# A change to a kernel

A Trainium2 kernel in Tile for eight cores. Each change is traced through the code before it is run; then its result is given, and at the end why.

## The inputs

From the reference program:

~~~python
kernel_name = 'mk_seq_preln_d2_jaxref_r8_01507e'
~~~

The reference program's inputs, by name, type and shape, before any split over the cores:

~~~text
L0_attn_x: bfloat16 [4, 512, 256]
L0_attn_Wq: bfloat16 [256, 2048]
L0_attn_bq: bfloat16 [2048]
L0_attn_Wk: bfloat16 [256, 2048]
L0_attn_bk: bfloat16 [2048]
L0_attn_Wv: bfloat16 [256, 2048]
L0_attn_bv: bfloat16 [2048]
L0_attn_Wo: bfloat16 [2048, 256]
L0_attn_bo: bfloat16 [256]
L0_ffn_w_router: bfloat16 [256, 8]
L0_ffn_w_fc: bfloat16 [8, 256, 256]
L0_ffn_w_proj: bfloat16 [8, 256, 256]
L1_attn_w_qkv: bfloat16 [256, 768]
L1_attn_w_out: bfloat16 [256, 256]
L1_ffn_gate_w: bfloat16 [256, 16]
L1_ffn_w1: bfloat16 [16, 256, 176]
L1_ffn_w3: bfloat16 [16, 256, 176]
L1_ffn_w2: bfloat16 [16, 176, 256]
~~~

## The kernel

This version passes the check below.

~~~python
from concourse import bass, mybir
from concourse.libnrt import CoreAddress, get_dma_mask_from_physical, logical_to_physical_core_id
BF = mybir.dt.bfloat16
F16 = mybir.dt.float16
F32 = mybir.dt.float32
ET = mybir.EngineType
AF = mybir.ActivationFunctionType
ALU = mybir.AluOpType
P = 128
AB = ("core_a", "core_b")
def input_shard_spec():
    return {
        "L0_attn_x": (AB, None, None),
        "L0_attn_Wk": (None, "hbm"),
        "L0_attn_bk": ("hbm",),
        "L0_attn_Wv": (None, "hbm"),
        "L0_attn_bv": ("hbm",),
        "L0_attn_Wo": ("hbm", None),
        "L1_attn_w_out": ("hbm", None),
    }
def route(arm, rank):
    base = arm.logical - arm.logical % 8
    me = logical_to_physical_core_id(arm.logical, 0)
    to = logical_to_physical_core_id(base + rank, 0)
    addr = CoreAddress.from_physical(to)
    return dict(pid=addr.pnc, routing_id=addr.rid, dma_engine_mask=get_dma_mask_from_physical(me, to))
class Kernel:
    def __init__(self, tc, ins, out):
        self.tc, self.nc, self.ins, self.out = tc, tc.nc, ins, out
    def run(self):
        tc = self.tc
        with (
            tc.sbuf_pool(name="const", bufs=1) as const,
            tc.sbuf_pool(name="work", bufs=2) as work,
            tc.psum_pool(name="psum", bufs=1) as psum,
        ):
            self.const, self.work, self.psum = const, work, psum
            with tc.manual_schedule():
                self.body()
    def ps(self, tag="p", dt=F32):
        n = {"a": 2, "p": 3, "o": 2, "t": 1}[tag]
        return self.psum.tile([P, 512 if dt == F32 else 1024], dt, name="ps_" + tag, tag=tag, bufs=n)
    def loads(self):
        nc, const, ins = self.nc, self.const, self.ins
        self.half = half = nc.partition_id() % 2
        c = lambda name, shape, dt=BF: const.tile(shape, dt, name=name)
        x = ins["L0_attn_x"]
        self.x_all = x_all = c("x_all", [P, 4, 256])
        xr = x[0].rearrange("(a p) c -> p a c", p=P)
        for a in range(2):
            nc.sync.dma_start(out=x_all[:, 2 * a:2 * a + 2, :], in_=xr[:, 2 * a:2 * a + 2, :])
        self.brow = brow = c("brow", [32, P])
        nc.scalar.dma_start(out=brow[0:16, :], in_=ins["L0_attn_bq"][:].rearrange("(s p) -> s p", p=P))
        nc.scalar.dma_start(out=brow[16:24, :], in_=ins["L0_attn_bk"][:].rearrange("(s p) -> s p", p=P))
        nc.scalar.dma_start(out=brow[24:32, :], in_=ins["L0_attn_bv"][:].rearrange("(s p) -> s p", p=P))
        self.wk = wk = c("wk", [P, 2, 1024])
        self.wv = wv = c("wv", [P, 2, 1024])
        self.wq = wq = c("wq", [P, 2, 2048])
        wqr = ins["L0_attn_Wq"][:, :].rearrange("(k p) n -> p k n", p=P)
        nc.sync.dma_start(out=wk[:], in_=ins["L0_attn_Wk"][:, :].rearrange("(k p) n -> p k n", p=P))
        for i in range(2):
            nc.sync.dma_start(out=wq[:, :, i * 1024:(i + 1) * 1024], in_=wqr[:, :, i * 1024:(i + 1) * 1024])
        nc.sync.dma_start(out=wv[:], in_=ins["L0_attn_Wv"][:, :].rearrange("(k p) n -> p k n", p=P))
        self.bo = bo = c("bo", [P, 256])
        nc.sync.dma_start(out=bo[:], in_=ins["L0_attn_bo"][:].unsqueeze(0).to_broadcast([P, 256]))
        self.wo = wo = c("wo", [P, 8, 256])
        nc.sync.dma_start(out=wo[:], in_=ins["L0_attn_Wo"][:, :].rearrange("(h p) n -> p h n", p=P))
        wr0b = c("wr0b", [P, 2, 8])
        nc.sync.dma_start(out=wr0b[:], in_=ins["L0_ffn_w_router"][:, :].rearrange("(k p) e -> p k e", p=P))
        wr1b = c("wr1b", [P, 2, 16])
        nc.sync.dma_start(out=wr1b[:], in_=ins["L1_ffn_gate_w"][:, :].rearrange("(k p) e -> p k e", p=P))
        self.wrb = {"wr0": wr0b, "wr1": wr1b}
        self.wfc = wfc = c("wfc", [P, 8, 2, 256])
        self.wpj = wpj = c("wpj", [P, 8, 2, 256])
        for e in range(0, 8, 4):
            nc.sync.dma_start(out=wfc[:, e:e + 4], in_=ins["L0_ffn_w_fc"][e:e + 4].rearrange("e (k p) d -> p e k d", p=P))
            nc.sync.dma_start(out=wpj[:, e:e + 4], in_=ins["L0_ffn_w_proj"][e:e + 4].rearrange("e (k p) d -> p e k d", p=P))
        self.wqkv = wqkv = c("wqkv", [P, 2, 3, P])
        w1src = ins["L1_attn_w_qkv"][:, :].rearrange("(k p) n -> p k n", p=P)
        for j in range(3):
            nc.sync.dma_start(out=wqkv[:, :, j, :], in_=w1src[:, :, bass.ds(half * 128 + j * 256, 128)])
        self.wout = wout = c("wout", [P, 256])
        nc.sync.dma_start(out=wout[:], in_=ins["L1_attn_w_out"][:, :])
        self.w1 = w1 = c("w1", [P, 2, 16, 176])
        self.w3 = w3 = c("w3", [P, 2, 16, 176])
        self.w2 = w2 = c("w2", [P, 22, 256])
        self.load_w13(0)
    def load_w13(self, part):
        nc, ins = self.nc, self.ins
        e = 8 * part
        if part:
            for w in (self.w1, self.w3):
                nc.gpsimd.memset(w[:, :, e, 0:1], 0.0)
        for k in range(2):
            for w, n in ((self.w1, "L1_ffn_w1"), (self.w3, "L1_ffn_w3")):
                nc.sync.dma_start(out=w[:, k, e:e + 8, :], in_=ins[n][e:e + 8].rearrange("e (k p) d -> k p e d", p=P)[k])
    def load_w2(self):
        nc, const, ins, w2 = self.nc, self.const, self.ins, self.w2
        nc.gpsimd.memset(w2[:, 0:22:11, 0:1], 0.0)
        w2r = ins["L1_ffn_w2"][:, :, :].rearrange("e i c -> (e i) c").rearrange("(g n t) c -> g n t c", g=2, t=11)
        for G in range(2):
            nc.sync.dma_start(out=w2[:, 11 * G:11 * G + 11, :], in_=w2r[G])
    def consts(self):
        nc, const = self.nc, self.const
        c = lambda name, shape, dt=BF: const.tile(shape, dt, name=name)
        nc.scalar.preload_act_table_set("exp_and_others")
        g = nc.gpsimd
        self.mhalf = mhalf = c("mhalf", [P, 4], F32)
        g.memset(mhalf[:], -0.5)
        self.ident = ident = c("ident", [P, P], F16)
        self.identb = identb = c("identb", [32, 32], BF)
        self.ident32 = ident32 = c("ident32", [P, P], F32)
        for t, n in ((ident, P), (identb, 32), (ident32, P)):
            g.memset(t[:], 1.0)
            g.affine_select(out=t[:], in_=t[:], pattern=[[-1, n]], compare_op=ALU.is_equal, fill=0.0, base=0, channel_multiplier=1)
        self.v = v = c("v", [P, 4, 8, 130], F16)
        g.memset(v[:, :, :, 128:130], 1.0)
        self.v1 = v1 = c("v1", [P, 4, 8, 18], F16)
        g.memset(v1[:], 1.0)
        self.warm = warm = c("warm", [P, 512], BF)
        g.memset(warm[:], 0.0)
    def late_consts(self):
        nc, const, g = self.nc, self.const, self.nc.gpsimd
        c = lambda name, shape, dt=BF: const.tile(shape, dt, name=name)
        self.sel = sel = c("sel", [16, 2 * P], F16)
        g.memset(sel[:], 0.5)
        g.affine_select(out=sel[:], in_=sel[:], pattern=[[1, 2 * P]], compare_op=ALU.is_ge, fill=0.0, base=0, channel_multiplier=-16)
        g.affine_select(out=sel[:], in_=sel[:], pattern=[[-1, 2 * P]], compare_op=ALU.is_ge, fill=0.0, base=15, channel_multiplier=16)
        self.xb = xb = c("xb", [P, 2, 256], F32)
        for j in range(2):
            g.tensor_tensor(out=xb[:, j:j + 1, :], in0=self.x_all[:, bass.ds(self.half + 2 * j, 1), :], in1=self.bo[:].unsqueeze(1), op=ALU.add)
    def stats(self, src, n=1):
        nc, work = self.nc, self.work
        n = len(src)
        st = work.tile([P, n, 6], F32, name="st", tag="st%d" % n)
        mv = work.tile([P, n, 2], F32, name="mv", tag="mv%d" % n)
        rs = work.tile([P, n], F32, name="rs", tag="rs%d" % n)
        for b in range(n):
            nc.vector.bn_stats(out=st[:, b, :], in_=src[b])
            nc.vector.bn_aggr(out=mv[:, b, :], in_=st[:, b, :])
        nc.vector.tensor_scalar(out=rs[:], in0=mv[:, :, 1], scalar1=1e-5, scalar2=None, op0=ALU.add)
        nc.gpsimd.tensor_tensor(out=rs[:], in0=rs[:], in1=self.mhalf[:, 0:n], op=ALU.pow)
        return mv, rs
    def norm(self, out, src, mv, rs, b=0):
        self.nc.vector.tensor_scalar(out=out, in0=src, scalar1=mv[:, b, 0:1], scalar2=rs[:, b:b + 1], op0=ALU.subtract, op1=ALU.mult)
    def send(self, dst, src_of, sem):
        tc, cc = self.tc, self.cc
        for arm in tc.SwitchCoreId([ET.Pool], n=128):
            r = arm.logical % 8
            cc.remote_dma(dst, src_of(1 - r % 2), remote_sem=sem, **route(arm, r ^ 1))
        cc.wait_inc(sem, 16, acquire=[dst])
    def start(self):
        nc, const, work = self.nc, self.const, self.work
        x_all = self.x_all
        for i in range(14):
            pw = self.ps("p")
            nc.tensor.matmul(pw[:], lhsT=self.warm[:, 0:P], rhs=self.warm[:], start=True, stop=True)
        mv, rs = self.stats([x_all[:, b, :] for b in range(4)])
        xn = const.tile([P, 4, 256], F16, name="xn0")
        for b in range(4):
            self.norm(xn[:, b, :], x_all[:, b, :], mv, rs, b)
        pb = self.ps("t", BF)
        nc.tensor.transpose(pb[:, 0:32], self.brow[:], self.identb[:])
        self.bT = bT = const.tile([P, 32], F32, name="bT")
        nc.scalar.copy(bT[:], pb[:, 0:32])
        self.xT = xT = const.tile([P, 2, 512], F16, name="xT")
        for k in range(2):
            pt = self.ps("o", F16)
            for b in range(4):
                nc.tensor.transpose(pt[:, b * P:(b + 1) * P], xn[:, b, k * P:(k + 1) * P], self.ident[:])
            (nc.vector.tensor_copy if k == 0 else nc.scalar.copy)(xT[:, k, :], pt[:, 0:512])
        self.xq = xq = const.tile([P, 2, 256], F16, name="xq")
        nc.vector.tensor_copy(xq[:], xT[:, :, bass.ds(self.half * 256, 256)])
        self.kT = const.tile([P, 8, 512], F16, name="kT")
        self.qT = const.tile([P, 8, 512], F16, name="qT")
        for h in range(0, 8, 2):
            self.proj_k(h, 0)
        qv = self.qT[:].rearrange("p h (t s) -> p h t s", s=16)
        for sp in range(8):
            ps = self.ps(("p", "a", "o")[sp % 3])
            for i in range(2):
                s = 2 * sp + i
                for k in range(2):
                    nc.tensor.matmul(ps[:, i * 256:(i + 1) * 256], lhsT=self.wq[:, k, s * P:(s + 1) * P], rhs=xq[:, k, :], start=k == 0, stop=k == 1)
            for i in range(2):
                s = 2 * sp + i
                src = ps[:, i * 256:(i + 1) * 256].rearrange("p (h t) -> p h t", h=8)
                if i == 0:
                    nc.vector.tensor_scalar(out=qv[:, :, :, s], in0=src, scalar1=bT[:, s:s + 1], scalar2=None, op0=ALU.add)
                else:
                    nc.scalar.activation(qv[:, :, :, s], src, AF.Identity, bias=bT[:, s:s + 1])
        for n in range(2):
            for tb in range(2):
                self.proj_v(tb, n)
    def proj_k(self, h, j):
        nc = self.nc
        ps = self.ps("p")
        tok = slice(j * 256, (j + 1) * 256)
        for i in range(2):
            for k in range(2):
                nc.tensor.matmul(ps[:, i * 256:(i + 1) * 256], lhsT=self.wk[:, k, (h + i) * P:(h + i + 1) * P], rhs=self.xT[:, k, tok], start=k == 0, stop=k == 1)
        nc.vector.tensor_scalar(out=self.kT[:, h, tok], in0=ps[:, 0:256], scalar1=self.bT[:, 16 + h:17 + h], scalar2=None, op0=ALU.add)
        nc.scalar.activation(self.kT[:, h + 1, tok], ps[:, 256:512], AF.Identity, bias=self.bT[:, 17 + h:18 + h])
    def proj_v(self, tb, n):
        nc = self.nc
        ps = self.ps("p")
        for k in range(2):
            nc.tensor.matmul(ps[:], lhsT=self.xT[:, k, tb * P:(tb + 1) * P], rhs=self.wv[:, k, n * 512:(n + 1) * 512], start=k == 0, stop=k == 1)
        dst = self.v[:, tb, n * 4:(n + 1) * 4, 0:128]
        src = ps[:].rearrange("p (h d) -> p h d", h=4)
        (nc.vector.tensor_copy if tb % 2 == 0 else nc.scalar.copy)(dst, src)
    COLS = (((0, 0, 0, 256), (1, 128, 256, 128)), ((0, 0, 0, 256), (1, 0, 256, 256), (2, 0, 512, 256), (3, 128, 768, 128)))
    def exps(self, j, mm, scale):
        nc, work = self.nc, self.work
        pt = work.tile([P, 896], BF, name="pT", tag="pT", bufs=6)
        cols = self.COLS[j]
        for g in range(0, len(cols), 2):
            ps = self.ps("a")
            c0 = cols[g][2]
            c = 0
            for kb, q0, off, n in cols[g:g + 2]:
                mm(ps[:, off - c0:off - c0 + n], kb, j * 256 + q0, n)
                c += n
            nc.scalar.activation(pt[:, c0:c0 + c], ps[:, 0:c], AF.Exp, scale=scale)
        d0 = 512 * j
        d = pt[:].rearrange("p (a b) -> p a b", b=P)[:, 4 * j:4 * j + 3:2, :]
        nc.gpsimd.affine_select(out=d, in_=d, pattern=[[0, 2], [1, P]], compare_op=ALU.is_ge, fill=0.0, base=0, channel_multiplier=-1)
        return pt
    def pcol(self, j, kb, qb):
        for b, q0, off, n in self.COLS[j]:
            if b == kb and qb * P >= q0:
                return off + qb * P - q0
        return None
    def att0(self, j):
        nc, const, work = self.nc, self.const, self.work
        outT = self.outT[j] = const.tile([P, 8, 256], F16, name="outT%d" % j)
        rec = const.tile([P, 8, 2], F32, name="rec0%d" % j)
        scale = 1.0 / float(P) ** 0.5
        pts, ons = {}, {}
        def s(h):
            def mm(out, kb, q0, n):
                nc.tensor.matmul(out, lhsT=self.kT[:, h, kb * P:(kb + 1) * P], rhs=self.qT[:, h, q0:q0 + n], start=True, stop=True)
            pts[h] = self.exps(j, mm, scale)
        def av(h):
            po = self.ps("o")
            pv = po[:, 0:258].rearrange("p (q d) -> p q d", q=2)
            for qb in range(2):
                kbs = [kb for kb in range(4) if self.pcol(j, kb, qb) is not None]
                for kb in kbs:
                    c = self.pcol(j, kb, qb)
                    nc.tensor.matmul(pv[:, qb, :], lhsT=pts[h][:, c:c + P], rhs=self.v[:, kb, h, 0:129], start=kb == 0, stop=kb == kbs[-1])
            nc.vector.reciprocal(rec[:, h, :], pv[:, :, 128])
            on = work.tile([P, 2, P], F16, name="on", tag="on", bufs=2)
            nc.vector.tensor_tensor(out=on[:], in0=pv[:, :, 0:128], in1=rec[:, h, :].unsqueeze(2).to_broadcast([P, 2, P]), op=ALU.mult)
            ons[h] = on
        def t(h):
            pt = self.ps("t", F16)
            for qb in range(2):
                nc.tensor.transpose(pt[:, qb * P:(qb + 1) * P], ons[h][:, qb, :], self.ident[:])
            nc.scalar.activation(outT[:, h, :], pt[:, 0:256], AF.Identity, bias=self.bT[:, 24 + h:25 + h])
        s(0)
        for h in range(8):
            if h + 1 < 8:
                s(h + 1)
            if j == 0:
                if h % 2 == 0:
                    self.proj_k(h, 1)
                else:
                    self.proj_v(2 + (h // 2) % 2, h // 4)
            av(h)
            if h:
                t(h - 1)
            yield
        t(7)
        yield
    def wo_stage(self, j):
        nc, const, work = self.nc, self.const, self.work
        outT = self.outT[j]
        part = const.tile([P, 2, 256], F32, name="part0%d" % j)
        ps = self.ps("p")
        for i in range(2):
            for h in range(8):
                nc.tensor.matmul(ps[:, i * 256:(i + 1) * 256], lhsT=outT[:, h, i * P:(i + 1) * P], rhs=self.wo[:, h, :], start=h == 0, stop=h == 7)
        nc.scalar.copy(part[:, 0, :], ps[:, 0:256])
        nc.vector.tensor_copy(part[:, 1, :], ps[:, 256:512])
        yield from self.reduce(part, self.xb[:, j:j + 1, :], self.r0[j], self.s_r0[j], "x2", j)
    def reduce(self, part, resid, rbuf, sem, name, j):
        nc, const = self.nc, self.const
        self.send(rbuf[:], lambda o: part[:, o, :], sem)
        if name == "x2" and j == 0:
            self.load_w13(1)
            self.load_w2()
        t = const.tile([P, 1, 256], F32, name=name + "t%d" % j)
        nc.vector.tensor_tensor(out=t[:], in0=part[:, bass.ds(self.half, 1), :], in1=resid, op=ALU.add)
        yield
        yield
        xo = const.tile([P, 256], F32, name=name + "_%d" % j)
        nc.vector.tensor_tensor(out=xo[:], in0=t[:, 0, :], in1=rbuf[:], op=ALU.add)
        self.xcur[j] = xo
        self.lnst[j] = self.stats([xo[:]])
        yield
    def ln_router(self, j, wr, E, pick):
        nc, work = self.nc, self.work
        xo = self.xcur[j]
        mv, rs = self.lnst[j]
        xn = work.tile([P, 256], F32, name="xn32", tag="xn32")
        self.norm(xn[:], xo[:], mv, rs)
        yield
        pt = self.ps("t")
        for k in range(2):
            nc.tensor.transpose(pt[:, k * P:(k + 1) * P], xn[:, pick(k)], self.ident32[:])
        xT = work.tile([P, 2, P], F16, name="xT16", tag="xT16")
        xT32 = work.tile([P, 2, P], F32, name="xT32", tag="xT32")
        nc.scalar.copy(xT[:].rearrange("p k t -> p (k t)"), pt[:, 0:256])
        nc.vector.tensor_copy(xT32[:].rearrange("p k t -> p (k t)"), pt[:, 0:256])
        self.xTc[j] = xT
        yield
        ps = self.ps("t")
        for k in range(2):
            nc.tensor.matmul(ps[:, 0:E], lhsT=xT32[:, k, :], rhs=wr[:, k, :], start=k == 0, stop=k == 1)
        tile = lambda n, w=E: work.tile([P, w], F32, name=n, tag=n + str(E))
        lg, m8, rep, nm, den, ex, w = tile("lg"), tile("m8", 8), tile("rep"), tile("nm", 1), tile("den", 1), tile("ex"), tile("wtok")
        v = nc.vector
        v.tensor_copy(lg[:], ps[:, 0:E])
        v.max(out=m8[:], in_=lg[:])
        v.tensor_scalar(out=nm[:], in0=m8[:, 0:1], scalar1=-1.0, scalar2=None, op0=ALU.mult)
        nc.scalar.activation(ex[:], lg[:], AF.Exp, bias=nm[:])
        nc.scalar.activation(den[:], m8[:, 1:2], AF.Exp, bias=nm[:])
        v.memset(m8[:, 2:8], 3.0e38)
        v.match_replace(out=rep[:], in_to_replace=m8[:], in_values=lg[:], imm_value=-3.0e38)
        v.tensor_tensor(out=rep[:], in0=rep[:], in1=lg[:], op=ALU.not_equal)
        v.tensor_scalar(out=den[:], in0=den[:], scalar1=1.0, scalar2=None, op0=ALU.add)
        v.reciprocal(den[:], den[:])
        v.scalar_tensor_tensor(out=w[:], in0=ex[:], scalar=den[:], in1=rep[:], op0=ALU.mult, op1=ALU.mult)
        self.wtok[j] = w
    def ffn0(self, j):
        nc, work, const = self.nc, self.work, self.const
        yield from self.ln_router(j, self.wr[0], 8, lambda k: slice(k * P, (k + 1) * P))
        xT, w = self.xTc[j], self.wtok[j]
        hs = {}
        self.acc = self.xcur[j]
        def up(e):
            ph = self.ps("p")
            for i in range(2):
                for d in range(2):
                    c = (2 * i + d) * P
                    for k in range(2):
                        nc.tensor.matmul(ph[:, c:c + P], lhsT=self.wfc[:, e + i, k, d * P:(d + 1) * P], rhs=xT[:, k, :], start=k == 0, stop=k == 1)
            r = work.tile([P, 512], BF, name="r", tag="r")
            nc.scalar.activation(r[:], ph[:], AF.Relu)
            h = work.tile([P, 2, 2, P], BF, name="h", tag="h")
            nc.vector.tensor_tensor(out=h[:].rearrange("p i d t -> p (i d t)"), in0=r[:], in1=r[:], op=ALU.mult)
            hs[e] = h
        def down(e):
            py = self.ps("p")
            for i in range(2):
                for d in range(2):
                    nc.tensor.matmul(py[:, i * 256:(i + 1) * 256], lhsT=hs[e][:, i, d, :], rhs=self.wpj[:, e + i, d, :], start=d == 0, stop=d == 1)
            for i in range(2):
                last = e + i == 7
                nxt = (const if last else work).tile([P, 256], F32, name="x3_%d" % j if last else "acc", **({} if last else dict(tag="acc")))
                nc.vector.scalar_tensor_tensor(out=nxt[:], in0=py[:, i * 256:(i + 1) * 256], scalar=w[:, e + i:e + i + 1], in1=self.acc[:], op0=ALU.mult, op1=ALU.add)
                self.acc = nxt
        up(0)
        yield
        for e in range(0, 8, 2):
            if e + 2 < 8:
                up(e + 2)
            down(e)
            yield
        self.xcur[j] = self.acc
        self.lnst[j] = self.stats([self.acc[:]])
        yield
    def l1_setup(self):
        nc, const = self.nc, self.const
        self.q1 = const.tile([P, 2, 512], F16, name="q1")
        self.k1 = const.tile([P, 512], F16, name="k1")
        self.wqe = wqe = const.tile([P, 2, 2, P], BF, name="wqe")
        nc.gpsimd.memset(wqe[:], 0.0)
        for eo in range(2):
            for k in range(2):
                pick = lambda t: t.rearrange("p (c i d) -> p c i d", c=4, i=2)[:, :, eo, :]
                nc.gpsimd.tensor_copy(pick(wqe[:, k, eo, :]), pick(self.wqkv[:, k, 0, :]))
    def qkv1(self, j, xt, hh):
        nc = self.nc
        ps = self.ps("p")
        for eo in range(2):
            for k in range(2):
                nc.tensor.matmul(ps[:, eo * P:(eo + 1) * P], lhsT=self.wqe[:, k, eo, :], rhs=xt[:, k, :], start=k == 0, stop=k == 1)
        for k in range(2):
            nc.tensor.matmul(ps[:, 256:384], lhsT=self.wqkv[:, k, 1, :], rhs=xt[:, k, :], start=k == 0, stop=k == 1)
        for k in range(2):
            nc.tensor.matmul(ps[:, 384:512], lhsT=xt[:, k, :], rhs=self.wqkv[:, k, 2, :], start=k == 0, stop=k == 1)
        tok = bass.ds(hh * P + j * 256, P)
        nc.vector.tensor_copy(self.q1[:, :, tok], ps[:, 0:256].rearrange("p (e t) -> p e t", e=2))
        nc.scalar.copy(self.k1[:, tok], ps[:, 256:384])
        nc.vector.tensor_copy(self.v1[:, bass.ds(hh + 2 * j, 1), :, 0:16], ps[:, 384:512].rearrange("p (o h d) -> p o h d", o=1, h=8))
    def att1(self, j):
        nc, const, work = self.nc, self.const, self.work
        mv, rs = self.lnst[j]
        xo = self.xcur[j]
        xn = work.tile([P, 256], F16, name="xn16", tag="xn16")
        self.norm(xn[:], xo[:], mv, rs)
        yield
        pt = self.ps("t", F16)
        for k in range(2):
            nc.tensor.transpose(pt[:, k * P:(k + 1) * P], xn[:, k * P:(k + 1) * P], self.ident[:])
        xT = const.tile([P, 2, P], F16, name="xT1%d" % j)
        nc.scalar.copy(xT[:].rearrange("p k t -> p (k t)"), pt[:, 0:256])
        self.send(self.xoth[j][:], lambda o: xT[:], self.s_x[j])
        yield
        self.qkv1(j, xT, self.half)
        yield
        self.qkv1(j, self.xoth[j], 1 - self.half)
        yield
        po = self.ps("o")
        pv = po[:, 0:272].rearrange("p (q h d) -> p q h d", q=2, h=8)
        rec = const.tile([P, 2, 8], F32, name="rec1%d" % j)
        pts = {}
        def s(h):
            c, eo = h // 2, h % 2
            row = slice(32 * c, 32 * c + 32)
            def mm(out, kb, q0, n):
                nc.tensor.matmul(out, lhsT=self.k1[row, kb * P:(kb + 1) * P], rhs=self.q1[row, eo, q0:q0 + n], start=True, stop=True, tile_position=(32 * c, 0))
            pts[h] = self.exps(j, mm, 0.25)
        def av(h):
            for qb in range(2):
                kbs = [kb for kb in range(4) if self.pcol(j, kb, qb) is not None]
                for kb in kbs:
                    c = self.pcol(j, kb, qb)
                    nc.tensor.matmul(pv[:, qb, h, :], lhsT=pts[h][:, c:c + P], rhs=self.v1[:, kb, h, 0:17], start=kb == 0, stop=kb == kbs[-1])
        s(0)
        s(1)
        yield
        for h in range(8):
            if h + 2 < 8:
                s(h + 2)
            av(h)
            yield
        nc.vector.reciprocal(rec[:], pv[:, :, :, 16])
        on = work.tile([P, 2, 8, 16], F16, name="on1", tag="on1")
        nc.vector.tensor_tensor(out=on[:], in0=pv[:, :, :, 0:16], in1=rec[:].unsqueeze(3).to_broadcast([P, 2, 8, 16]), op=ALU.mult)
        yield
        pt = self.ps("t", F16)
        for qb in range(2):
            nc.tensor.transpose(pt[:, qb * P:(qb + 1) * P], on[:, qb, :, :].rearrange("p h d -> p (h d)"), self.ident[:])
        oT = work.tile([P, 256], F16, name="oT", tag="oT")
        nc.scalar.copy(oT[:], pt[:, 0:256])
        yield
        part = const.tile([P, 2, 256], F32, name="part1%d" % j)
        ps = self.ps("p")
        for qb in range(2):
            nc.tensor.matmul(ps[:, qb * 256:(qb + 1) * 256], lhsT=oT[:, qb * P:(qb + 1) * P], rhs=self.wout[:], start=True, stop=True)
        nc.scalar.copy(part[:, 0, :], ps[:, 0:256])
        nc.vector.tensor_copy(part[:, 1, :], ps[:, 256:512])
        yield
        yield from self.reduce(part, self.xcur[j][:].unsqueeze(1), self.r1[j], self.s_r1[j], "x4", j)
    def ffn1(self, j):
        nc, work, const = self.nc, self.work, self.const
        x4 = self.xcur[j]
        yield from self.ln_router(j, self.wr[1], 16, lambda k: slice(k * P, (k + 1) * P))
        xT, w = self.xTc[j], self.wtok[j]
        us, hs = {}, {}
        w1f, w3f = (t[:].rearrange("p k e d -> p k (e d)") for t in (self.w1, self.w3))
        WB = work.tile([P, 2, P], BF, name="WB", tag="WB")
        def up(i):
            m = 2 * i
            pg = self.ps(self.ffn1_tags[j][i % len(self.ffn1_tags[j])])
            for q, wt in ((0, w1f), (1, w3f)):
                for a in range(2):
                    c = (2 * q + a) * P
                    G, t = divmod(m + a, 11)
                    for k in range(2):
                        nc.tensor.matmul(pg[:, c:c + P], lhsT=wt[:, k, 1408 * G + t:1408 * G + 1408:11], rhs=xT[:, k, :], start=k == 0, stop=k == 1)
            us[i] = pg
        def act(i):
            pg = us[i]
            t = work.tile([P, 256], F32, name="th", tag="th", bufs=3)
            nc.scalar.activation(t[:], pg[:, 0:256], AF.Tanh, scale=0.5)
            uw = work.tile([P, 256], BF, name="uw", tag="uw", bufs=3)
            wb = WB[:] if i == 5 else WB[:, i // 6:i // 6 + 1, :].to_broadcast([P, 2, P])
            nc.vector.tensor_tensor(out=uw[:].rearrange("p (a t) -> p a t", a=2), in0=pg[:, 256:512].rearrange("p (a t) -> p a t", a=2), in1=wb, op=ALU.mult)
            s = work.tile([P, 256], BF, name="si", tag="si", bufs=3)
            nc.vector.scalar_tensor_tensor(out=s[:], in0=t[:], scalar=1.0, in1=pg[:, 0:256], op0=ALU.add, op1=ALU.mult)
            h = work.tile([P, 256], BF, name="hh", tag="hh", bufs=4)
            nc.gpsimd.tensor_tensor(out=h[:], in0=s[:], in1=uw[:], op=ALU.mult)
            hs[i] = h
        wb16 = work.tile([P, 16], F16, name="wb16")
        nc.vector.tensor_copy(wb16[:], w[:])
        up(0)
        yield
        pw = self.ps("t", F16)
        nc.tensor.transpose(pw[0:16, 0:P], wb16[:], self.ident[:])
        wT = work.tile([16, P], F16, name="wT")
        nc.scalar.copy(wT[:], pw[0:16, 0:P])
        up(1)
        yield
        pb = self.ps("p")
        for G in range(2):
            nc.tensor.matmul(pb[:, G * P:(G + 1) * P], lhsT=self.sel[:, G * P:(G + 1) * P], rhs=wT[:], start=True, stop=True)
        nc.scalar.copy(WB[:].rearrange("p g t -> p (g t)"), pb[:, 0:256])
        act(0)
        yield
        act(1)
        py = self.ps("o")
        def down(i):
            for a in range(2):
                m = 2 * i + a
                nc.tensor.matmul(py[:, 0:256], lhsT=hs[i][:, a * P:(a + 1) * P], rhs=self.w2[:, m, :], start=m == 0, stop=m == 21)
        up(2)
        yield
        for i in range(2, 11):
            if i + 1 < 11:
                up(i + 1)
            act(i)
            down(i - 2)
            yield
        down(9)
        yield
        down(10)
        x5 = const.tile([P, 256], BF, name="x5_%d" % j)
        nc.vector.tensor_tensor(out=x5[:], in0=py[:, 0:256], in1=x4[:], op=ALU.add)
        inc = self.cc.remote_dma_broadcast_einops(self.gat[j][:], x5[:], remote_sem=self.s_g[j], repeat="R p f -> S p R f")
        self.cc.wait_inc(self.s_g[j], inc, acquire=[self.gat[j][:]])
        yield
        for q, eng in ((0, nc.sync), (1, nc.scalar if j else nc.sync)):
            dst = self.out[2 * q:2 * q + 2, j * 256:(j + 1) * 256, :].rearrange("b (f p) c -> p b f c", p=P)
            src = self.gat[j][:, 4 * q:4 * q + 4, :].rearrange("p (b f) c -> p b f c", b=2)
            for b in range(2):
                eng.dma_start(out=dst[:, b], in_=src[:, b])
        yield
    def body(self):
        nc, tc, const = self.nc, self.tc, self.const
        self.xcur, self.lnst, self.xTc, self.wtok, self.outT = {}, {}, {}, {}, {}
        self.ffn1_tags = (("p",), ("p", "a"))
        self.loads()
        self.consts()
        mk = lambda n, s, dt: [const.tile(s, dt, name="%s_%d" % (n, j)) for j in range(2)]
        self.r0, self.r1 = mk("r0", [P, 256], F32), mk("r1", [P, 256], F32)
        self.xoth = mk("xoth", [P, 2, P], F16)
        self.gat = mk("gat", [P, 8, 256], BF)
        bufs = [t[:] for ts in (self.r0, self.r1, self.xoth, self.gat) for t in ts]
        with tc.collective(replica_groups=[list(range(8))], shared_outs=bufs, sems=8) as cc:
            self.cc = cc
            s = cc.sems
            self.s_r0, self.s_x, self.s_r1, self.s_g = s[0:2], s[2:4], s[4:6], s[6:8]
            self.start()
            self.late_consts()
            self.wr = []
            for n, e, key in (("wr0", 8, "L0_ffn_w_router"), ("wr1", 16, "L1_ffn_gate_w")):
                t = const.tile([P, 2, e], F32, name=n)
                nc.gpsimd.tensor_copy(t[:], self.wrb[n][:])
                self.wr.append(t)
            self.l1_setup()
            for _ in self.att0(0):
                pass
            A = self.stream_a()
            B = self.stream_b()
            live = [A, B]
            while live:
                for g in list(live):
                    try:
                        next(g)
                    except StopIteration:
                        live.remove(g)
    def stream_a(self):
        yield from self.wo_stage(0)
        yield from self.ffn0(0)
        yield from self.att1(0)
        yield from self.ffn1(0)
    def stream_b(self):
        yield from self.att0(1)
        yield from self.wo_stage(1)
        yield from self.ffn0(1)
        yield from self.att1(1)
        yield from self.ffn1(1)
def kernel(tc, ins, outs):
    Kernel(tc, ins, outs[0]).run()
~~~

## The check

Each version is built for the chip and then run in the instruction-level simulator with its race detector on. The run must end, and the outputs must be finite and agree with the reference within bounds. A version can fail by a data race, a semaphore race, a deadlock, NaN or inf, wrong values, a read of memory that it has not written, or a refusal by the build. The simulator fills memory that was never written with NaN and refuses most reads of bytes that still belong to an earlier tile. Tile gives a tile its slot at its first write; tiles of one tag take their slots in the order in which the code first writes them, while other ready work may be reordered; a deadlock over slots is found when the kernel is built.

## Change 1, to the kernel above

~~~diff
--- before.py
+++ after.py
@@ -7,6 +7,7 @@
 AF = mybir.ActivationFunctionType
 ALU = mybir.AluOpType
 P = 128
+FORCE = P
 AB = ("core_a", "core_b")
 def input_shard_spec():
     return {
@@ -117,6 +118,8 @@
         g.memset(v[:, :, :, 128:130], 1.0)
         self.v1 = v1 = c("v1", [P, 4, 8, 18], F16)
         g.memset(v1[:], 1.0)
+        self.onecol = onecol = c("onecol", [P, 1])
+        g.memset(onecol[:], 1.0)
         self.warm = warm = c("warm", [P, 512], BF)
         g.memset(warm[:], 0.0)
     def late_consts(self):
@@ -231,10 +234,74 @@
             if b == kb and qb * P >= q0:
                 return off + qb * P - q0
         return None
+    def unsafe(self, rec):
+        nc, work = self.nc, self.work
+        lim = work.tile([P, 2], F32, name="lim", tag="lim")
+        good = work.tile([P, 1], BF, name="good", tag="good")
+        flag = work.tile([1, 1], mybir.dt.int32, name="flag", tag="flag")
+        nc.vector.tensor_reduce(out=lim[:, 0:1], in_=rec, axis=mybir.AxisListType.X, op=ALU.max)
+        nc.vector.tensor_reduce(out=lim[:, 1:2], in_=rec, axis=mybir.AxisListType.X, op=ALU.min)
+        nc.vector.tensor_scalar(out=lim[:, 0:1], in0=lim[:, 0:1], scalar1=1e30, scalar2=None, op0=ALU.is_lt)
+        nc.vector.scalar_tensor_tensor(out=good[:], in0=lim[:, 1:2], scalar=1e-30, in1=lim[:, 0:1], op0=ALU.is_gt, op1=ALU.mult)
+        ps = self.ps("t")
+        nc.tensor.matmul(ps[0:1, 0:1], lhsT=good[:], rhs=self.onecol[:], start=True, stop=True)
+        nc.vector.tensor_copy(flag[:], ps[0:1, 0:1])
+        return nc.values_load(flag[:], engines=(ET.PE, ET.Activation, ET.DVE, ET.Pool), min_val=0, max_val=P)
+    def exact(self, j, qb, scale, mm, vals, out, dst):
+        nc, work = self.nc, self.work
+        nk = 2 * j + qb + 1
+        ps = self.ps("a")
+        mm(ps[:, 0:nk * P], nk * P)
+        s = work.tile([P, 512], F32, name="xs", tag="xs", bufs=1)
+        nc.scalar.activation(s[:, 0:nk * P], ps[:, 0:nk * P], AF.Copy, scale=scale)
+        d = s[:, (nk - 1) * P:nk * P]
+        nc.gpsimd.affine_select(out=d, in_=d, pattern=[[-1, P]], compare_op=ALU.is_ge, fill=-3.0e38, base=0, channel_multiplier=1)
+        m = work.tile([P, 2], F32, name="xm", tag="xm", bufs=1)
+        nc.vector.tensor_reduce(out=m[:, 0:1], in_=s[:, 0:nk * P], axis=mybir.AxisListType.X, op=ALU.max)
+        nc.vector.tensor_scalar(out=m[:, 0:1], in0=m[:, 0:1], scalar1=-1.0, scalar2=None, op0=ALU.mult)
+        p = work.tile([P, 512], F16, name="xp", tag="xp", bufs=1)
+        nc.scalar.activation(p[:, 0:nk * P], s[:, 0:nk * P], AF.Exp, bias=m[:, 0:1], accum_out=m[:, 1:2])
+        nc.vector.reciprocal(m[:, 1:2], m[:, 1:2])
+        pt = self.ps("t", F16)
+        for kb in range(nk):
+            nc.tensor.transpose(pt[:, kb * P:(kb + 1) * P], p[:, kb * P:(kb + 1) * P], self.ident[:])
+        q = work.tile([P, 512], F16, name="xq", tag="xq", bufs=1)
+        nc.vector.tensor_copy(q[:, 0:nk * P], pt[:, 0:nk * P])
+        for kb in range(nk):
+            nc.tensor.matmul(out, lhsT=q[:, kb * P:(kb + 1) * P], rhs=vals(kb), start=kb == 0, stop=kb == nk - 1)
+        nc.vector.tensor_scalar(out=dst, in0=out, scalar1=m[:, 1:2], scalar2=None, op0=ALU.mult)
+    def exact0(self, j):
+        nc, work = self.nc, self.work
+        for h in range(8):
+            on = work.tile([P, 2, P], F16, name="xon", tag="on", bufs=2)
+            for qb in range(2):
+                q0 = (2 * j + qb) * P
+                po = self.ps("p")
+                self.exact(j, qb, 1.0 / float(P) ** 0.5,
+                           lambda out, n: nc.tensor.matmul(out, lhsT=self.qT[:, h, q0:q0 + P], rhs=self.kT[:, h, 0:n], start=True, stop=True),
+                           lambda kb: self.v[:, kb, h, 0:128], po[:, 0:P], on[:, qb, :])
+            self.out_t(j, h, on)
+    def out_t(self, j, h, on):
+        nc = self.nc
+        pt = self.ps("t", F16)
+        for qb in range(2):
+            nc.tensor.transpose(pt[:, qb * P:(qb + 1) * P], on[:, qb, :], self.ident[:])
+        nc.scalar.activation(self.outT[j][:, h, :], pt[:, 0:256], AF.Identity, bias=self.bT[:, 24 + h:25 + h])
+    def exact1(self, j, on):
+        nc = self.nc
+        for h in range(8):
+            c, eo = h // 2, h % 2
+            row = slice(32 * c, 32 * c + 32)
+            for qb in range(2):
+                q0 = (2 * j + qb) * P
+                po = self.ps("p")
+                self.exact(j, qb, 0.25,
+                           lambda out, n: nc.tensor.matmul(out, lhsT=self.q1[row, eo, q0:q0 + P], rhs=self.k1[row, 0:n], start=True, stop=True, tile_position=(32 * c, 0)),
+                           lambda kb: self.v1[:, kb, h, 0:16], po[:, 0:16], on[:, qb, h, :])
     def att0(self, j):
         nc, const, work = self.nc, self.const, self.work
         outT = self.outT[j] = const.tile([P, 8, 256], F16, name="outT%d" % j)
-        rec = const.tile([P, 8, 2], F32, name="rec0%d" % j)
+        rec = self.rec[j] = const.tile([P, 8, 2], F32, name="rec0%d" % j)
         scale = 1.0 / float(P) ** 0.5
         pts, ons = {}, {}
         def s(h):
@@ -254,10 +321,7 @@
             nc.vector.tensor_tensor(out=on[:], in0=pv[:, :, 0:128], in1=rec[:, h, :].unsqueeze(2).to_broadcast([P, 2, P]), op=ALU.mult)
             ons[h] = on
         def t(h):
-            pt = self.ps("t", F16)
-            for qb in range(2):
-                nc.tensor.transpose(pt[:, qb * P:(qb + 1) * P], ons[h][:, qb, :], self.ident[:])
-            nc.scalar.activation(outT[:, h, :], pt[:, 0:256], AF.Identity, bias=self.bT[:, 24 + h:25 + h])
+            self.out_t(j, h, ons[h])
         s(0)
         for h in range(8):
             if h + 1 < 8:
@@ -274,15 +338,21 @@
         t(7)
         yield
     def wo_stage(self, j):
-        nc, const, work = self.nc, self.const, self.work
+        nc, tc, const, work = self.nc, self.tc, self.const, self.work
         outT = self.outT[j]
         part = const.tile([P, 2, 256], F32, name="part0%d" % j)
-        ps = self.ps("p")
-        for i in range(2):
-            for h in range(8):
-                nc.tensor.matmul(ps[:, i * 256:(i + 1) * 256], lhsT=outT[:, h, i * P:(i + 1) * P], rhs=self.wo[:, h, :], start=h == 0, stop=h == 7)
-        nc.scalar.copy(part[:, 0, :], ps[:, 0:256])
-        nc.vector.tensor_copy(part[:, 1, :], ps[:, 256:512])
+        def wo():
+            ps = self.ps("p")
+            for i in range(2):
+                for h in range(8):
+                    nc.tensor.matmul(ps[:, i * 256:(i + 1) * 256], lhsT=outT[:, h, i * P:(i + 1) * P], rhs=self.wo[:, h, :], start=h == 0, stop=h == 7)
+            nc.scalar.copy(part[:, 0, :], ps[:, 0:256])
+            nc.vector.tensor_copy(part[:, 1, :], ps[:, 256:512])
+        ok = self.unsafe(self.rec[j][:].rearrange("p h q -> p (h q)"))
+        wo()
+        with tc.If(ok < FORCE):
+            self.exact0(j)
+            wo()
         yield from self.reduce(part, self.xb[:, j:j + 1, :], self.r0[j], self.s_r0[j], "x2", j)
     def reduce(self, part, resid, rbuf, sem, name, j):
         nc, const = self.nc, self.const
@@ -338,7 +408,7 @@
         yield from self.ln_router(j, self.wr[0], 8, lambda k: slice(k * P, (k + 1) * P))
         xT, w = self.xTc[j], self.wtok[j]
         hs = {}
-        self.acc = self.xcur[j]
+        acc = [self.xcur[j]]
         def up(e):
             ph = self.ps("p")
             for i in range(2):
@@ -359,8 +429,8 @@
             for i in range(2):
                 last = e + i == 7
                 nxt = (const if last else work).tile([P, 256], F32, name="x3_%d" % j if last else "acc", **({} if last else dict(tag="acc")))
-                nc.vector.scalar_tensor_tensor(out=nxt[:], in0=py[:, i * 256:(i + 1) * 256], scalar=w[:, e + i:e + i + 1], in1=self.acc[:], op0=ALU.mult, op1=ALU.add)
-                self.acc = nxt
+                nc.vector.scalar_tensor_tensor(out=nxt[:], in0=py[:, i * 256:(i + 1) * 256], scalar=w[:, e + i:e + i + 1], in1=acc[0][:], op0=ALU.mult, op1=ALU.add)
+                acc[0] = nxt
         up(0)
         yield
         for e in range(0, 8, 2):
@@ -368,8 +438,8 @@
                 up(e + 2)
             down(e)
             yield
-        self.xcur[j] = self.acc
-        self.lnst[j] = self.stats([self.acc[:]])
+        self.xcur[j] = acc[0]
+        self.lnst[j] = self.stats([acc[0][:]])
         yield
     def l1_setup(self):
         nc, const = self.nc, self.const
@@ -396,7 +466,7 @@
         nc.scalar.copy(self.k1[:, tok], ps[:, 256:384])
         nc.vector.tensor_copy(self.v1[:, bass.ds(hh + 2 * j, 1), :, 0:16], ps[:, 384:512].rearrange("p (o h d) -> p o h d", o=1, h=8))
     def att1(self, j):
-        nc, const, work = self.nc, self.const, self.work
+        nc, tc, const, work = self.nc, self.tc, self.const, self.work
         mv, rs = self.lnst[j]
         xo = self.xcur[j]
         xn = work.tile([P, 256], F16, name="xn16", tag="xn16")
@@ -440,20 +510,29 @@
         nc.vector.reciprocal(rec[:], pv[:, :, :, 16])
         on = work.tile([P, 2, 8, 16], F16, name="on1", tag="on1")
         nc.vector.tensor_tensor(out=on[:], in0=pv[:, :, :, 0:16], in1=rec[:].unsqueeze(3).to_broadcast([P, 2, 8, 16]), op=ALU.mult)
-        yield
-        pt = self.ps("t", F16)
-        for qb in range(2):
-            nc.tensor.transpose(pt[:, qb * P:(qb + 1) * P], on[:, qb, :, :].rearrange("p h d -> p (h d)"), self.ident[:])
-        oT = work.tile([P, 256], F16, name="oT", tag="oT")
-        nc.scalar.copy(oT[:], pt[:, 0:256])
+        ok = self.unsafe(rec[:].rearrange("p q h -> p (q h)"))
         yield
         part = const.tile([P, 2, 256], F32, name="part1%d" % j)
-        ps = self.ps("p")
-        for qb in range(2):
-            nc.tensor.matmul(ps[:, qb * 256:(qb + 1) * 256], lhsT=oT[:, qb * P:(qb + 1) * P], rhs=self.wout[:], start=True, stop=True)
-        nc.scalar.copy(part[:, 0, :], ps[:, 0:256])
-        nc.vector.tensor_copy(part[:, 1, :], ps[:, 256:512])
-        yield
+        def tr():
+            pt = self.ps("t", F16)
+            for qb in range(2):
+                nc.tensor.transpose(pt[:, qb * P:(qb + 1) * P], on[:, qb, :, :].rearrange("p h d -> p (h d)"), self.ident[:])
+            oT = work.tile([P, 256], F16, name="oT", tag="oT")
+            nc.scalar.copy(oT[:], pt[:, 0:256])
+            return oT
+        def wout(oT):
+            ps = self.ps("p")
+            for qb in range(2):
+                nc.tensor.matmul(ps[:, qb * 256:(qb + 1) * 256], lhsT=oT[:, qb * P:(qb + 1) * P], rhs=self.wout[:], start=True, stop=True)
+            nc.scalar.copy(part[:, 0, :], ps[:, 0:256])
+            nc.vector.tensor_copy(part[:, 1, :], ps[:, 256:512])
+        oT = tr()
+        yield
+        wout(oT)
+        yield
+        with tc.If(ok < FORCE):
+            self.exact1(j, on)
+            wout(tr())
         yield from self.reduce(part, self.xcur[j][:].unsqueeze(1), self.r1[j], self.s_r1[j], "x4", j)
     def ffn1(self, j):
         nc, work, const = self.nc, self.work, self.const
@@ -531,7 +610,7 @@
         yield
     def body(self):
         nc, tc, const = self.nc, self.tc, self.const
-        self.xcur, self.lnst, self.xTc, self.wtok, self.outT = {}, {}, {}, {}, {}
+        self.xcur, self.lnst, self.xTc, self.wtok, self.outT, self.rec = {}, {}, {}, {}, {}, {}
         self.ffn1_tags = (("p",), ("p", "a"))
         self.loads()
         self.consts()
~~~

### Trace

1. Hunks in order.
- `FORCE = P`, i.e. 128.
- `onecol` [128,1] bf16 in const, memset on Pool.
- `unsafe`: work tags `lim`, `good`, `flag`; one PSUM "t" tile; a register load on PE, Activation, DVE and Pool.
- `exact`: PSUM "a" and "t"; work tags `xs`, `xm`, `xp`, `xq` with bufs=1.
- `exact0`, `exact1`: PSUM "p"; `exact0` also tag "on". `out_t` is the old body of `t(h)`.
- `att0`: `rec` kept in `self.rec[j]`.
- `wo_stage`: projection wrapped in `wo()`, flag, `tc.If`, second `wo()`.
- `ffn0`: `self.acc` becomes a local list.
- `att1`: flag after `on`, closures `tr` and `wout`, `tc.If` before `reduce`.
- `body`: `self.rec` dictionary.

2. Flag arithmetic. Is `rec` fully written? Eight trips of `reciprocal(rec[:, h, :])` fill [P,8,2]; in att1 one reciprocal fills [P,2,8]. `lim[:,0]` is max, then (max < 1e30) gives 1 or 0; `good` = (min > 1e-30) times that. The bf16 ones are exact. The matmul has K=128, M=1, N=1, so the fp32 sum is 128 when every row is good. `flag` is int32 in SBUF, copied by DVE from PSUM; 128 converts exactly and lies in 0..P. `ok < 128` is then false and the block is skipped. Denominators are sums of exp of scaled scores of normalised activations, so neither bound should be met; either branch should still give a valid attention.

3. Operands of `unsafe`. `onecol` is written by Pool in `consts()`, before `start()`, and Tile orders Pool to PE. Each DVE instruction starts at partition 0, so no quadrant mismatch arises. The matmul writes one PSUM column of a fresh "t" tile, with start=True, so old has_written bits do not matter. Is the "t" slot free (bufs=1)? The previous user, `out_t(7)` or the last transposes of another stream, is drained by a copy already issued in the same trip; no generator holds "t" over a yield except by a completed copy.

4. `exact` shapes. With j=0, qb=0: nk=1, 128 columns. With j=1, qb=1: nk=4, 512 fp32 columns, exactly one bank. The diagonal select keeps q - k >= 0 with pattern -1 and multiplier 1: queries are on partitions, keys free, which is the right direction. Max is negated into `m[:,0]`, and Exp accumulates into `m[:,1]`, a different byte range. The fp16 transpose of 4 blocks fills 512 of 1024 elements, with even aligned runs. Output: q^T times v, K=128 keys, then scaled by the reciprocal. GpSimd touches only `s` in SBUF. In `exact1`, q1 and k1 share rows 32c..32c+31 and tile_position (32c,0); q1 already has zeros for the other head. Nothing illegal here.

5. Late binding: do the lambdas see a wrong h or q0? `self.exact(...)` calls them before the loop advances. `self.wout[:]` inside the local function `wout` is an attribute, so it is not shadowed.

6. Slots in the If blocks, with the two generators run in turns. A: wo_stage turns 1-3, ffn0 4-11, att1 12-30 with its If in turn 28, ffn1 from 31. B: att0 1-9, wo_stage from 10 with its If there, ffn0 13-20, att1 21-39 with its If in turn 37.
Turn 1: A's If uses "on", "p", "a", "t" before B has begun; att0(0) has finished.
Turn 10: A is in `down(6)`; its "p" tiles are consumed in the same turn.
Turn 28: A's If; B holds one "o" (`po`) and pT tiles, none of which `exact1` asks for.

7. Turn 37 is the sharp one. A has run i=2: `up(3)`, `act(2)`, `down(0)`. `us[3]` sits in one of 3 "p" slots until turn 38. B's `exact1` asks for 16 `po` tiles and one more for `wout`. Would strict rotation stall on the third? It would: that slot's reader `act(3)` comes after the If. But slots come from a free pool, and the base code already needs that: in turn 44 B allocates `pb` while its `us[0]` is unread and A has used up8, up9, up10 around it; rotation would land `pb` on `us[0]`'s slot, whose reader `act(0)` is later. The base builds, so the remaining two "p" slots serve the 17 tiles, each consumed inside the block.

8. "a" slots at turn 37: A's tags for j=0 are only "p", so both "a" slots are free. `xs`, `xp`, `xq`, `xm` have one buffer, but each trip's last read precedes the next trip's first write.

9. Does a skipped If leave something unwritten? `part` is written by `wo()` or `wout(oT)` before the block, `outT` and `on` likewise. Tiles first written in the block are read only there. The second writes to `part` and `on` follow their earlier accesses by tracked dependencies. PSUM stays at 2+3+2+1 = 8 banks.

10. Do cores diverge around a collective? The If holds no DMA and no `send`; `reduce` follows on both paths, so each peer still sends once per semaphore and `wait_inc(sem, 16)` is met. SP has no instruction in the block, matching the engine list without SP. The register `ok` is loaded in A's turn 25 and used in 28; A's later sends do not rewrite it by any printed line. How the builder treats an If within a collective is not printed.

11. `acc[0]`: starts at `xcur[j]`, eight updates, the last in const `x3_j`; the tag "acc" has two slots and each update reads the one before. Streams do not overlap in ffn0 (4-11 against 13-20). The same values result.

12. SBUF growth is about 4 KiB per partition for `xs`, `xp` and `xq`; weights are about 75 KiB, and the total stays under 208 KiB.

13. Weighing. No fault was followed to a failure. The riskiest new access is the "p" allocation in the If at turn 37 while `us[3]` is held; free-pool slots close it, as `pb` in turn 44 already requires. What remains is unprinted behaviour of the conditional block under a manual schedule. A pass is expected.

Verdict before the run: it passes the check (chance of passing: 76 in 100).

### Result

The version deadlocked.

~~~text
concourse.bass_interp.DeadlockException: Deadlock detected!
Tile ps_p_3438 (needed by I-3437, BassTileConditionalBlock from kernel.py::533) is waiting for a slot of tag 'p' of pool 'psum' (bufs=3); only 1 of that tag's slots is held (by ps_p_3418), but this control-flow block can't start until as many are free as its body uses.
If the tiles on a line above must be live at the same time, raise bufs= for their tag or give some of them another tag.
Core 0, ins I-3848, BassTileSwitchBlock from kernel.py::151 deadlocked waiting for instruction I-3846, InstTensorCopy from kernel.py::527 to complete in instruction I-3848
Core 0, ins I-3848, BassTileSwitchBlock from kernel.py::151 deadlocked waiting for instruction I-3847, InstTensorCopy from kernel.py::528 to complete in instruction I-3848
Core 0, ins I-3848, BassTileSwitchBlock from kernel.py::151 deadlocked waiting for instruction I-3437, BassTileConditionalBlock from kernel.py::533 to start in instruction I-3848
Core 0, ins I-3977, InstRemoteWaitInc from kernel.py::154 deadlocked waiting for instruction I-3905, InstRemoteDMAHostgenTriggerAnt from kernel.py::153 to start in instruction I-3977
Core 0, ins I-3977, InstRemoteWaitInc from kernel.py::154 deadlocked waiting for instruction I-3968, InstRemoteDMAHostgenTriggerAnt from kernel.py::153 to start in instruction I-3977
~~~

## Trying a fix

The conditional block I-3437 at line 533 is the `tc.If` of `att1(1)`, reached in turn 37. Its first tile, ps_p_3438, is the first `po` of `exact1`. The holder ps_p_3418 is `pg` of stream A's `up(3)`: eight matmuls, eight numbers of `act(2)` and two of `down(0)` lead exactly to 3437. Its reader `act(3)` comes in turn 38, behind the block. Step 7 saw this tile but took two free slots as enough. A block reserves its slots before it starts: the 17 "p" tiles, 16 from `po = self.ps("p")` inside the loops and one in `wout`, claim all three. The later switch and remote waits only follow. The body must need at most two slots; one `po` for all of `exact1` gives that without touching `ffn1` or the eight-bank total.

~~~diff
--- before.py
+++ after.py
@@ -290,4 +290,5 @@
     def exact1(self, j, on):
         nc = self.nc
+        po = self.ps("p")
         for h in range(8):
             c, eo = h // 2, h % 2
@@ -295,5 +296,4 @@
             for qb in range(2):
                 q0 = (2 * j + qb) * P
-                po = self.ps("p")
                 self.exact(j, qb, 0.25,
                            lambda out, n: nc.tensor.matmul(out, lhsT=self.q1[row, eo, q0:q0 + P], rhs=self.k1[row, 0:n], start=True, stop=True, tile_position=(32 * c, 0)),
~~~

The block now creates two "p" tiles, `po` and the `ps` of `wout`, and two of three slots are free beside `us[3]`. Both "a" slots and the "t" slot are free there. Reusing `po` adds a write-after-read dependency per pass, which Tile tracks, and each group starts afresh. The two blocks of `wo_stage` and the one of `att1(0)` meet no held "p" tile. The remaining risk is a fault in lowering or running the conditionals that the deadlock hid. Chance of passing: 77 in 100.

The patched version passed the check.

The run confirms that the block of `exact1` can start with two "p" tiles beside the held one. It does not check the block's values if the flag stays at 128, as step 2 expects, and the patched version was not run on a chip. The patch cures the fault and gives up the rotation of `po` between passes. `exact0` still creates its `po` per pass; its blocks meet no held "p" tile.

## Why change 1 failed

The message gives the rule: a control-flow block cannot start until as many slots of a tag are free as its body uses. Here the reader `act(3)`, traced behind the block, did not come forward to free one. Before the change there was no `tc.If` in the streams: each "p" tile took a single slot, and the held tile's reader could follow in the next turn.

On a chip. The build stops while the instructions are being ordered, so no program exists and nothing reaches a chip.

The trace in hindsight. Step 7 found the right turn, the right held tile and the right block, then closed the suspicion with "so the remaining two "p" slots serve the 17 tiles, each consumed inside the block". It assumed that tiles inside a `tc.If` take slots one at a time, as `pb` does in straight code. The `pb` of turn 44 concerns a single allocation and says nothing about a block. Setting `bufs=3` and 17 body tiles beside the held `us[3]` would have shown the risk; that the block demands its slots at its start comes from the message.

Step 13 repeats the false closure. The other If visits recount correctly: in turns 1, 10 and 28 no "p" tile is held over the block. Step 8's finding that both "a" slots are free at turn 37 holds, and the patched version still relies on it, because `exact` takes its score tiles from that tag.

To carry over. When a control-flow block such as a `tc.If` is added under a manual schedule, count for each tag the slots its body uses, up to `bufs`, as needed all at once at its start. Add every other tile of that tag, one that the body does not use, that is first written before the block and last read after it; the sum must not exceed `bufs`.
